# A change to a kernel

A Trainium2 kernel in Tile for eight cores. Each change is traced through the code before it is run; then its result is given, and at the end why.

## The inputs

From the reference program:

~~~python
kernel_name = 'mk_macaron_d1_jaxref_r4_01f609'
_drawn_inputs = setup_float32
def setup_float32(seed: int=0):
    np.random.seed(seed)
    _w = jnp.asarray
    def _L0_attn_setup():
        import jax, jax.numpy as jnp
        import numpy as np
        HEAD_NUM = 16
        NEG_BIG = 1000000.0
        key = jax.random.key(0)
        ks = jax.random.split(key, 5)
        E = 256
        B, S = (1, 1024)
        x = jax.random.normal(ks[0], (B, S, E), dtype=jnp.float32)
        W1 = jax.random.normal(ks[1], (E, 3 * E), dtype=jnp.float32) * (1.0 / np.sqrt(E))
        b1 = jax.random.normal(ks[2], (3 * E,), dtype=jnp.float32) * 0.02
        Wp = jax.random.normal(ks[3], (E, E), dtype=jnp.float32) * (1.0 / np.sqrt(E))
        bp = jax.random.normal(ks[4], (E,), dtype=jnp.float32) * 0.02
        return {'x': x, 'W1': W1, 'b1': b1, 'Wp': Wp, 'bp': bp}
    _L0_attn_in = _L0_attn_setup()
    def _L0_ffn_setup():
        import jax, jax.numpy as jnp
        import numpy as np
        NUM_EXPERTS = 8
        EXPERT_CAPACITY = 2.0
        key = jax.random.key(0)
        k1, k2, k3, k4 = jax.random.split(key, 4)
        B, T, C, H, E = (4, 1024, 256, 1024, NUM_EXPERTS)
        x = jax.random.normal(k1, (B, T, C), jnp.float32)
        gate_w = jax.random.normal(k2, (C, E), jnp.float32) * 0.02
        w1 = jax.random.normal(k3, (E, C, H), jnp.float32) * 0.02
        w2 = jax.random.normal(k4, (E, H, C), jnp.float32) * 0.02
        return {'x': x, 'gate_w': gate_w, 'w1': w1, 'w2': w2}
    _L0_ffn_in = _L0_ffn_setup()
    _d = {'L0_attn_x': _L0_attn_in['x'], 'L0_attn_W1': _L0_attn_in['W1'], 'L0_attn_b1': _L0_attn_in['b1'], 'L0_attn_Wp': _L0_attn_in['Wp'], 'L0_attn_bp': _L0_attn_in['bp'], 'L0_ffn_gate_w': _L0_ffn_in['gate_w'], 'L0_ffn_w1': _L0_ffn_in['w1'], 'L0_ffn_w2': _L0_ffn_in['w2']}
    _x0 = _d['L0_attn_x']
    _d['L0_attn_x'] = jax.random.normal(jax.random.fold_in(jax.random.key(0), 1), (4, 1024, 256), dtype=_x0.dtype)
    del _x0
    return _d
def setup_float32(seed=0):
    import zlib
    import numpy as np
    out = dict(_drawn_inputs(seed))
    spreads = {}
    factors = {'L0_attn_bp': 2.937}
    for name, (base, spread) in spreads.items():
        noise = np.random.default_rng([zlib.crc32(name.encode()), seed]).standard_normal(out[name].shape)
        drawn = base * np.exp(spread * noise) if base else spread * noise
        out[name] = jnp.asarray(drawn.astype(out[name].dtype))
    for name, factor in factors.items():
        out[name] = (out[name] * factor).astype(out[name].dtype)
    return out
def setup_inputs():
    return {k: jnp.asarray(v).astype(jnp.bfloat16) for k, v in setup_float32(0).items()}
~~~

## The kernel

This version passes the check below. Parts that the changes do not touch are left out, as marked.

~~~python
import numpy as np
import ml_dtypes
import concourse.bass as bass
import concourse.tile as tile
from concourse import mybir
from concourse.libnrt import (
    PhysicalAddress,
    get_dma_mask_from_physical,
    logical_to_physical_core_id,
)
BF = mybir.dt.bfloat16
F32 = mybir.dt.float32
ALU = mybir.AluOpType
ACTF = mybir.ActivationFunctionType
AX = mybir.AxisListType
ET = mybir.EngineType
GROUPS = [list(range(8))]
NT = 8
TT = 1024
NPASS = 5
SAFE = 70.0
def input_shard_spec():
    return {
        "L0_attn_x": (("core_a", "core_b"), None, None),
        "L0_attn_W1": (None, "hbm"),
        "L0_attn_b1": ("hbm",),
        "L0_ffn_w1": ("hbm", None, None),
        "L0_ffn_w2": ("hbm", None, None),
    }
def kernel(tc, ins, outs):
# ... lines 31 to 35 left out
    work = st.enter_context(tc.sbuf_pool(name="work", bufs=1))
    dpool = st.enter_context(tc.tile_pool(name="dram", bufs=1, space=bass.MemoryType.DRAM))
    psp = st.enter_context(tc.psum_pool(name="psum", bufs=1))
    PS = psp.tile([128, 4096], F32, name="PS")
    def bank(k, n=512):
        return PS[:, 512 * k:512 * k + n]
    def bankb(k):
        return PS[:, 512 * k:512 * k + 512].bitcast(BF)
    P = np.arange(128)
    eye = np.eye(128)
    tab1 = np.concatenate([eye, np.ones((128, 128))], axis=1)
    tab2 = np.concatenate([(P[:, None] < P[None, :]) * 1.0 - 256.0 * eye, (P[:, None] <= P[None, :]) * 1.0,
                           np.tile(np.arange(256) - 256.0, (128, 1)),
# ... lines 49 to 53 left out
    fcols = [P[:, None] - 256.0, P[:, None] - 128.0, np.full((128, 1), 1e-5),
             (P[:, None] // 16 == np.arange(8)[None, :]) * 1.0,
             np.tile(thr0, (128, 1)), np.tile(np.diff(thr0, prepend=0.0), (128, 1))]
    steps = np.concatenate([np.concatenate([np.full(15, 1.0), jj]) / 16.0 ** k for k in range(1, NPASS)])
    fcols += [np.tile(steps, (128, 1)), np.tile(steps * 2.0 ** -15, (128, 1)),
              1.0 * P[:, None], np.tile(128.0 * np.arange(8), (128, 1)), np.tile(jj, (128, 1)), np.tile(jj - 16.0, (128, 1))]
    def table(eng, arrs, dt, npdt, name):
        arr = np.ascontiguousarray(arrs.astype(npdt))
        t = const.tile(list(arr.shape), dt, name=name)
        eng.dma_start(out=t[:], in_=nc.inline_tensor(arr, name="tab_" + name)[:])
        return t
    nc.scalar.preload_act_table_set("natural_log_exp_and_others")
    hv = nc.vector.partition_id() % 2
    wz = const.tile([128, 512], BF, name="wz")
    nc.vector.memset(wz[:], 0.0)
    nc.vector.memset(wz[:, bass.ds(hv, 1)], 0.0)
    xb = const.tile([128, NT, 256], BF, name="xb")
    xsrc = ins["L0_attn_x"][0].rearrange("(i p) c -> p i c", p=128)
    def loadx(eng, k):
        eng.dma_start(out=xb[:, 2 * k:2 * k + 2, :], in_=xsrc[:, 2 * k:2 * k + 2, :])
# ... lines 74 to 78 left out
    gw = const.tile([128, 2, 8], BF, name="gw")
# ... lines 80 to 82 left out
    identb, onesb = cb1[:, 0:128], cb1[:, 128:256]
# ... lines 84 to 91 left out
    NST = (NPASS - 1) * 31
    o_ = 43 + 2 * NST
    p_c, i128_c, iota_c, iotam_c = cf[:, o_:o_ + 1], cf[:, o_ + 1:o_ + 9], cf[:, o_ + 9:o_ + 25], cf[:, o_ + 25:o_ + 41]
    idx = const.tile([128, 4, 32], mybir.dt.uint16, name="idx")
    nc.gpsimd.memset(idx[:], 0)
    idxt = const.tile([128, 3, 66], mybir.dt.uint16, name="idxt")
    nc.gpsimd.memset(idxt[:], 0)
    yTs = []
    for e in range(3):
        y_ = const.tile([128, 258, 2], BF, name=f"yT{e}")
        nc.gpsimd.memset(y_[:, 256:258, :], 0.0)
        yTs.append(y_)
    xnT = const.tile([128, TT, 2], BF, name="xnT")
    step_c = [cf[:, 43 + q * NST:43 + (q + 1) * NST].rearrange("p (k j) -> p k j", j=31) for q in range(2)]
    w1s, w2s = [], []
    for e in range(4):
        a = const.tile([128, 2, 1024], BF, name=f"w1_{e}")
        nc.sync.dma_start(out=a[:], in_=ins["L0_ffn_w1"][e].rearrange("(c p) h -> p c h", p=128))
        b = const.tile([128, 8, 256], BF, name=f"w2_{e}")
# ... lines 111 to 113 left out
    wa = const.tile([128, 2, 384], BF, name="wa")
# ... lines 115 to 118 left out
    wp = const.tile([128, 2, 256], BF, name="wp")
# ... lines 120 to 122 left out
    brow = const.tile([1, 640], BF, name="brow")
    nc.sync.dma_start(out=brow[:, 0:384], in_=ins["L0_attn_b1"].rearrange("(o n) -> o n", o=1))
    nc.sync.dma_start(out=brow[:, 384:640], in_=ins["L0_attn_bp"].rearrange("(o n) -> o n", o=1))
    fin = const.tile([128, 4, 8, 256], BF, name="fin")
    nc.gpsimd.memset(fin[:], 0.0)
    recv1 = const.tile([128, NT, 256], BF, name="recv1")
    recv2 = const.tile([128, TT], BF, name="recv2")
    recv3 = const.tile([128, 4, 256], BF, name="recv3")
    cc = st.enter_context(tc.collective(
        replica_groups=GROUPS, shared_outs=[fin[:], recv1[:], recv2[:], recv3[:]], sems=12))
    def peer(arm, rank):
        base = arm.logical - arm.logical % 8
        phys = logical_to_physical_core_id(base + rank, arm.node_id_4)
        return PhysicalAddress.from_phys(phys), get_dma_mask_from_physical(arm.pa.phys, phys)
    def send(items):
        for arm in tc.SwitchCoreId([ET.Pool]):
            pa, mask = peer(arm, (arm.logical % 8) ^ 1)
            for dst, src, slot in items:
                cc.remote_dma(dst, src, remote_sem=cc.sems[slot], pid=pa.pnc, routing_id=pa.rid, dma_engine_mask=mask)
    def recv_wait(items):
        for arm in tc.SwitchCoreId([ET.Pool]):
            pa, mask = peer(arm, (arm.logical % 8) ^ 1)
            for dst, slot in items:
                cc.wait_inc(cc.sems[slot], bin(mask).count("1"), acquire=[dst])
    wav = wa.rearrange("p c (h t d) -> p c h t d", h=8, t=3)
    brv = brow[:, 0:384].rearrange("p (h t d) -> p h t d", h=8, t=3)
    wqk = const.tile([128, 2, 2, 128], BF, name="wqk")
    bqr = const.tile([1, 2, 128], BF, name="bqr")
    for t in range(2):
        for c in range(2):
            nc.gpsimd.tensor_copy(out=wqk[:, c, t].rearrange("p (h d) -> p h d", h=8), in_=wav[:, c, :, t, :])
        nc.gpsimd.tensor_copy(out=bqr[:, t].rearrange("p (h d) -> p h d", h=8), in_=brv[:, :, t, :])
    bqk = const.tile([128, 2], F32, name="bqk")
    bvb = const.tile([128, 128], F32, name="bvb")
    bpb = const.tile([128, 256], F32, name="bpb")
    gsum = const.tile([128, 8], F32, name="gsum")
    class Banks:
        def __init__(self, ks):
            self.ks, self.n = ks, 0
        def next(self):
            self.n += 1
            return self.ks[(self.n - 1) % len(self.ks)]
    def stats(srcs, stt, i0, n):
        for k in range(n):
            nc.vector.bn_stats(out=stt[:, i0 + k, :], in_=srcs[k])
    def ln_scalars(stt, i0, n, nm, between=None):
        s = stt[:, i0:i0 + n, :]
        t = work.tile([128, 7, n], F32, tag=f"ln{nm}", name="ln_t")
# ... lines 171 to 183 left out
    def gate_logits(wb, src_b, tb):
        pg = bank(wb.next(), 64).rearrange("p (i e) -> p i e", e=8)
        xT = work.tile([128, 2, TT], BF, tag="xT", name="xT")
        for hf in range(2):
            o = 512 * hf
            ps = [bankb(k)[:, 0:512] for k in tb[hf]]
            for c in range(2):
                for i in range(4):
                    nc.tensor.transpose(ps[c][:, i * 128:(i + 1) * 128], src_b(4 * hf + i)[:, c * 128:(c + 1) * 128], identb)
                if hf == 1 and c == 1:
                    nc.vector.tensor_copy(out=xT[:, c, o:o + 512], in_=ps[c])
                else:
                    nc.scalar.copy(out=xT[:, c, o:o + 512], in_=ps[c])
        for i in range(NT):
            for c in range(2):
# ... lines 199 to 201 left out
    def gate(pg, mean, rs):
        u = work.tile([128, NT, 8], F32, tag="g_u", name="g_u")
        lg = work.tile([128, NT, 8], F32, tag="g_l", name="g_l")
        mx = work.tile([128, NT], F32, tag="g_m", name="g_m")
        sme = work.tile([128, NT], F32, tag="g_s", name="g_s")
        p = work.tile([128, NT, 4], F32, tag="p", name="p")
        B8 = [128, NT, 8]
        nc.vector.tensor_tensor(out=u[:], in0=mean.unsqueeze(2).to_broadcast(B8),
                                in1=gsum[:].unsqueeze(1).to_broadcast(B8), op=ALU.mult)
        nc.vector.tensor_tensor(out=u[:], in0=pg, in1=u[:], op=ALU.subtract)
        nc.vector.tensor_reduce(out=mx[:], in_=u[:], axis=AX.X, op=ALU.max)
        nc.vector.tensor_tensor(out=u[:], in0=u[:], in1=mx[:].unsqueeze(2).to_broadcast(B8), op=ALU.subtract)
        nc.vector.tensor_tensor(out=lg[:], in0=u[:], in1=rs.unsqueeze(2).to_broadcast(B8), op=ALU.mult)
        ex = nc.scalar.activation(out=lg[:], in_=lg[:], func=ACTF.Exp)
        nc.vector.tensor_reduce(out=sme[:], in_=lg[:], axis=AX.X, op=ALU.add)
        nc.vector.reciprocal(out=sme[:], in_=sme[:])
        nc.vector.tensor_tensor(out=p[:], in0=lg[:, :, bass.ds(hv * 4, 4)],
                                in1=sme[:].unsqueeze(2).to_broadcast([128, NT, 4]), op=ALU.mult)
        with tc.issue_after(ex.ins):
            nc.scalar.preload_act_table(ACTF.Gelu)
        return p
    def transposed(k, b, xn):
        ps = bankb(k)[:, 512 * (b % 2):512 * (b % 2) + 512].rearrange("p (c n) -> p c n", c=2)
        for r in range(2):
            for c in range(2):
                nc.tensor.transpose(ps[:, c, r * 128:(r + 1) * 128], xn[:, 2 * b + r, c * 128:(c + 1) * 128], identb)
        nc.scalar.copy(out=xnT[:, b * 256:(b + 1) * 256, :].rearrange("p n c -> p c n"), in_=ps)
    def search(wb, p, xn):
        with tc.manual_schedule(engines={ET.PE, ET.DVE}):
            return search_(wb, p, xn)
    def search_(wb, p, xn):
        lo = work.tile([128, 4], F32, tag="lo", name="lo")
        hi = work.tile([128, 4], F32, tag="hi", name="hi")
        T = work.tile([128, 4, NPASS - 1, 32], F32, tag="T", name="T")
        G3 = [128, NT, 16]
        def cnt(e):
            return bank(wb.ks[e // 2])[:, 16 * (e % 2):16 * (e % 2) + 16]
        def choose(k, e):
            sl = work.tile([128, 16], F32, tag=f"sl{e}", name="sl")
            nc.vector.scalar_tensor_tensor(out=sl[:], in0=cnt(e), scalar=256.0,
                                           in1=dthr_c if k == 1 else T[:, e, k - 2, 0:16], op0=ALU.is_ge, op1=ALU.mult,
                                           accum_out=lo[:, e:e + 1] if k == NPASS else T[:, e, k - 1, 0:1])
        def widths(e):
            nc.vector.scalar_tensor_tensor(out=T[:, e, :, 1:32], in0=step_c[0], scalar=T[:, e, 0, 0:1],
                                           in1=step_c[1], op0=ALU.mult, op1=ALU.max)
        def mask(k, e, ind):
            pe_ = p[:, :, e:e + 1].to_broadcast(G3)
            if k == 0:
                nc.vector.tensor_tensor(out=ind, in0=pe_, in1=thr_c.unsqueeze(1).to_broadcast(G3), op=ALU.is_ge)
            else:
                nc.vector.scalar_tensor_tensor(out=ind, in0=pe_, scalar=T[:, e, k - 1, 0:1],
                                               in1=T[:, e, k - 1, 16:32].unsqueeze(1).to_broadcast(G3),
                                               op0=ALU.subtract, op1=ALU.is_ge)
        for k in range(NPASS + 1):
            for g in ((0, 1), (2, 3)):
# ... lines 257 to 262 left out
                if k < NPASS:
                    ind = work.tile([128, NT, 2, 16], BF, tag=f"ind{g[0]}", name="ind", bufs=2)
# ... lines 265 to 267 left out
                    for i in range(NT):
                        nc.tensor.matmul(cg, lhsT=onesb, rhs=ind[:, i].rearrange("p a b -> p (a b)"),
                                         start=(i == 0), stop=(i == NT - 1))
                    n = 2 * k + g[0] // 2
                    if n in (3, 5, 6, 8):
                        transposed(wb.ks[2], (3, 5, 6, 8).index(n), xn)
                    else:
                        warm(wb.ks[3], 1)
                    warm(wb.ks[3], 1, 448 if n < 3 else 192)
        nc.vector.tensor_tensor(out=hi[:], in0=lo[:], in1=T[:, :, NPASS - 2, 1], op=ALU.add)
        return lo, hi
    def positions(wb, p, lo, hi):
        E8 = [128, NT, 4]
        mk = work.tile([128, NT, 2, 4], BF, tag="mk", name="mk")
        mm = work.tile([128, NT, 4], BF, tag="mm", name="mm")
        nc.vector.tensor_tensor(out=mm[:], in0=p[:], in1=lo[:].unsqueeze(1).to_broadcast(E8), op=ALU.is_ge)
        nc.vector.tensor_tensor(out=mk[:, :, 0, :], in0=p[:], in1=hi[:].unsqueeze(1).to_broadcast(E8), op=ALU.is_ge)
        nc.vector.tensor_tensor(out=mk[:, :, 1, :], in0=mm[:], in1=mk[:, :, 0, :], op=ALU.subtract)
        pos = bank(wb.ks[0], 64).rearrange("p (a b c) -> p a b c", a=NT, b=2)
        nc.tensor.matmul(pos.rearrange("p a b c -> p (a b c)"), lhsT=posw,
                         rhs=mk[:].rearrange("p a b c -> p (a b c)"), start=True, stop=False, skip_group_check=True)
        for i in range(NT):
            n = NT - 1 - i
            if n:
                nc.tensor.matmul(pos[:, i + 1:].rearrange("p a b c -> p a (b c)"), lhsT=onesb,
                                 rhs=mk[:, i].rearrange("p b c -> p (b c)").unsqueeze(1).to_broadcast([128, n, 8]),
                                 start=False, stop=False, skip_group_check=True)
            nc.tensor.matmul(pos[:, :, 1, :], lhsT=onesb, rhs=mk[:, i, 0, :].unsqueeze(1).to_broadcast([128, NT, 4]),
                             start=False, stop=(i == NT - 1), skip_group_check=True)
        pa = work.tile([128, NT, 4], F32, tag="pa", name="pa")
        posf = work.tile([128, NT, 4], F32, tag="posf", name="posf")
        nc.vector.tensor_copy(out=pa[:], in_=pos[:, :, 0, :])
        nc.vector.tensor_tensor(out=posf[:], in0=pos[:, :, 1, :], in1=pa[:], op=ALU.min)
        return posf
    def slot_digits(posf):
        ps_ = work.tile([128, 3, NT, 4], mybir.dt.int32, tag="posi", name="posi")
        nc.vector.tensor_copy(out=ps_[:, 0], in_=posf[:])
        nc.vector.tensor_scalar(out=ps_[:, 1], in0=ps_[:, 0], scalar1=15, scalar2=None, op0=ALU.bitwise_and)
        nc.vector.tensor_scalar(out=ps_[:, 2], in0=ps_[:, 0], scalar1=4, scalar2=None, op0=ALU.arith_shift_right)
        return ps_
    def slots_cat(ps_, pcat, order):
        if order is None:
            nc.scalar.copy(out=pcat[:, 0].rearrange("p e i -> p i e"), in_=ps_[:])
        else:
            for k in range(2):
                nc.vector.tensor_copy(out=pcat[:, 0, :, 4 * k:4 * k + 4].rearrange("p e i -> p i e"),
                                      in_=ps_[:, bass.ds(order[k], 4), :])
    def weights_cat(p, order):
        pcat = work.tile([128, 2, 4, NT], BF, tag="pcat", name="pcat")
        if order is None:
            nc.scalar.mul(out=pcat[:, 1].rearrange("p e i -> p i e"), in_=p[:], mul=0.5)
        else:
            for k in range(2):
                nc.vector.tensor_scalar(out=pcat[:, 1, :, 4 * k:4 * k + 4].rearrange("p e i -> p i e"),
                                        in0=p[:, bass.ds(order[k], 4), :], scalar1=0.5, scalar2=None, op0=ALU.mult)
        return pcat
    last = {}
    def warm(k, n, cols=512):
        for _ in range(n):
            nc.tensor.matmul(bank(k, cols), lhsT=identb, rhs=wz[:, 0:cols], start=True, stop=True, skip_group_check=True)
    def experts(wb, accs, xn, p, posf, pcat, nm, order):
        sels, selts, ys, hs, wqs, gs = {}, {}, {}, {}, {}, {}
        U32 = mybir.dt.uint32
        rows = dpool.tile([64, 128], BF, name=f"rows_{nm}")
        prs2 = {}
        def ROWS():
            slots_cat(posf, pcat, order)
            pst = bankb(wb.next())
            nc.tensor.transpose(pst[0:64, 0:128], pcat[:].rearrange("p w e i -> p (w e i)"), identb)
            rs_ = work.tile([64, 128], BF, tag="rowsb", name="rowsb")
            nc.scalar.copy(out=rs_[:], in_=pst[0:64, 0:128])
            nc.sync.dma_start(out=rows[:], in_=rs_[:])
            rv = rows[:].rearrange("(w e i) t -> w e (i t)", w=2, e=4)
            for e in range(3, 4):
                prs = work.tile([128, 2, TT], BF, tag="prs", name="prs")
                nc.sync.dma_start(out=prs[:], in_=rv[:, e, :].partition_broadcast(128))
                prs2[e] = prs
        def G0():
            sel = work.tile([128, NT, 256], BF, tag="sel", name="sel")
            xg = [bank(wb.next(), 256) for _ in range(2)]
            for i in range(NT):
                nc.vector.tensor_scalar(out=sel[:, i, :], in0=iot, scalar1=posf[:, i, 0:1], scalar2=None, op0=ALU.is_equal)
                for c in range(2):
                    nc.tensor.matmul(xg[c], lhsT=xn[:, i, c * 128:(c + 1) * 128], rhs=sel[:, i, :],
                                     start=(i == 0), stop=(i == NT - 1))
            xs = work.tile([128, 2, 256], BF, tag="xs0", name="xs")
            nc.scalar.copy(out=xs[:, 0, :], in_=xg[0])
            nc.vector.tensor_copy(out=xs[:, 1, :], in_=xg[1])
            sels[0] = xs.rearrange("p c n -> p n c")
        def G(e):
            G3 = [128, NT, 16]
            a = work.tile(G3, BF, tag="oha", name="oha", bufs=2)
            b0 = work.tile(G3, BF, tag="ohb", name="ohb", bufs=2)
            nv = 3 if e < 3 else 2
            b = work.tile([128, NT, 3, 16], BF, tag="ohv", name="ohv", bufs=2)
            nc.vector.tensor_tensor(out=b0[:], in0=pos[:, 2, :, e:e + 1].to_broadcast(G3),
                                    in1=iotam_c.unsqueeze(1).to_broadcast(G3), op=ALU.is_equal)
            nc.vector.tensor_tensor(out=a[:], in0=pos[:, 1, :, e:e + 1].to_broadcast(G3),
                                    in1=iota_c.unsqueeze(1).to_broadcast(G3), op=ALU.is_equal)
            v0 = 0
            if e > 0:
                nc.scalar.mul(out=b[:, :, 0, :], in_=b0[:], mul=p_c)
                nc.vector.tensor_tensor(out=b[:, :, 1, :], in0=b0[:], in1=i128_c.unsqueeze(2).to_broadcast(G3), op=ALU.mult)
            else:
                v0 = 2
            if e < 3:
                nc.vector.tensor_tensor(out=b[:, :, 2, :], in0=b0[:], in1=p[:, :, e:e + 1].to_broadcast(G3), op=ALU.mult)
            ar = work.tile([128, NT, 8, 16], BF, tag="ohr", name="ohr")
            nc.vector.tensor_copy(out=ar[:], in_=a[:].unsqueeze(2).to_broadcast([128, NT, 8, 16]))
            pi = bank(wb.next(), 48)
            for i in range(NT):
                nc.tensor.matmul(pi[:, 16 * v0:16 * nv], lhsT=ar[:, i].rearrange("p g q -> p (g q)"),
                                 rhs=b[:, i, v0:nv].rearrange("p v c -> p (v c)"), start=(i == 0), stop=(i == NT - 1))
            if e > 0:
                with nc.allow_low_precision(reason="a sum of two small integers, exact"):
                    nc.vector.tensor_reduce(out=idx[:, e, 0:16], in_=pi[:, 0:32].rearrange("p (v c) -> p c v", v=2),
                                            axis=AX.X, op=ALU.add)
                xs = work.tile([128, 258, 2], BF, tag=f"xs{e}", name="xs")
                nc.gpsimd.indirect_copy(xs[:].rearrange("p n c -> p (n c)").bitcast(U32), xnT[:].rearrange("p n c -> p (n c)").bitcast(U32),
                                        idx[:, e, 0:17], i_know_this_is_slow=True)
                sels[e] = xs
            if e < 3:
                wq = work.tile([16, 16, 16], BF, tag="wq", name="wq", bufs=3)
                nc.vector.tensor_tensor(out=wq[:], in0=pi[0:16, 32:48].unsqueeze(2).to_broadcast([16, 16, 16]), in1=spread_c, op=ALU.mult)
                wqs[e] = wq
        def INV():
            val = work.tile([128, 3, NT], F32, tag="val", name="val")
            for k in range(2):
                src = posf[:, 4 * k:4 * k + 4, 0:3] if order is None else posf[:, bass.ds(order[k], 4), 0:3]
                nc.vector.tensor_scalar(out=val[:, :, 4 * k:4 * k + 4].rearrange("p e i -> p i e"), in0=src, scalar1=256.0,
                                        scalar2=256.0, op0=ALU.add, op1=ALU.min)
            vg = work.tile([128, 3, NT, 8], BF, tag="vg", name="vg")
            V4 = [128, 3, NT, 8]
            nc.vector.tensor_tensor(out=vg[:], in0=val[:].unsqueeze(3).to_broadcast(V4),
                                    in1=hm_c.unsqueeze(1).unsqueeze(1).to_broadcast(V4), op=ALU.mult)
            pv_ = bank(wb.next(), 192)
            nc.tensor.matmul(pv_, lhsT=wrap_c, rhs=vg[:].rearrange("p e i g -> p (e i g)"), start=True, stop=True)
            nc.vector.tensor_copy(out=idxt[:, :, 0:64], in_=pv_.rearrange("p (e c) -> p e c", e=3))
        def YT(e):
            pw = bank(wb.next(), 256)
            nc.tensor.matmul(pw, lhsT=onesb[0:16, :], rhs=wqs[e][:].rearrange("p c q -> p (c q)"), start=True, stop=True)
            wr = work.tile([128, 256], BF, tag="wr", name="wr", bufs=2)
            nc.scalar.copy(out=wr[:], in_=pw)
            py = bank(wb.next()).rearrange("p (c n) -> p c n", c=2)
            for c in range(2):
                for ht in range(8):
                    nc.tensor.matmul(py[:, c, :], lhsT=w2s[e][:, ht, c * 128:(c + 1) * 128], rhs=hs[e][:, ht, :],
                                     start=(ht == 0), stop=(ht == 7))
            yt = yTs[e]
            nc.vector.tensor_tensor(out=yt[:, 0:256, :].rearrange("p n c -> p c n"), in0=py,
                                    in1=wr[:].unsqueeze(1).to_broadcast([128, 2, 256]), op=ALU.mult)
            g = work.tile([128, 2, 1032], BF, tag=f"big{e}", name="g")
            for hf in range(2):
                nc.gpsimd.indirect_copy(g[:, hf].bitcast(U32), yt[:].rearrange("p n c -> p (n c)").bitcast(U32),
                                        idxt[:, e, 32 * hf:32 * hf + 33], i_know_this_is_slow=True)
            gs[e] = g
        def T(e):
            for i in range(NT):
                g = gs[e][:, i // 4, 0:1024].rearrange("p (n c) -> p n c", c=2)
                for c in range(2):
                    o = (i % 2) * 256 + c * 128
                    nc.tensor.matmul(bank(accs[i // 2])[:, o:o + 128], lhsT=g[:, (i % 4) * 128:(i % 4 + 1) * 128, c], rhs=identb,
                                     start=(e == 0 and i % 2 == 0 and c == 0), stop=False, skip_group_check=True)
        def PR(e):
            selt = work.tile([128, 2, TT], BF, tag="selt3", name="selt")
            for jt in range(2):
                nc.vector.scalar_tensor_tensor(out=selt[:, jt, :], in0=prs2[e][:, 0, :], scalar=jt_c[jt], in1=prs2[e][:, 1, :],
                                               op0=ALU.is_equal, op1=ALU.mult)
            selts[e] = selt
        def H(e, qs=range(4)):
            xs = sels[e]
            if e not in hs:
                hs[e] = work.tile([128, 8, 256], BF, tag="h", name="h", bufs=2)
            h = hs[e]
            for q in qs:
                ph = bank(wb.next()).rearrange("p (c n) -> p c n", c=2)
                for r in range(2):
                    ht = 2 * q + r
                    for c in range(2):
                        nc.tensor.matmul(ph[:, r, :], lhsT=w1s[e][:, c, ht * 128:(ht + 1) * 128], rhs=xs[:, 0:256, c],
                                         start=(c == 0), stop=(c == 1))
                last["gelu"] = nc.scalar.activation(out=h[:, 2 * q:2 * q + 2, :], in_=ph, func=ACTF.Gelu)
        def Y(e):
            y = work.tile([128, 2, 256], BF, tag=f"y{e}", name="y")
            for jt in range(2):
                py = bank(wb.next(), 256)
                for ht in range(8):
                    nc.tensor.matmul(py, lhsT=hs[e][:, ht, jt * 128:(jt + 1) * 128], rhs=w2s[e][:, ht, :],
                                     start=(ht == 0), stop=(ht == 7))
                nc.scalar.copy(out=y[:, jt, :], in_=py)
            ys[e] = y
        def S(e):
            for b in range(4):
                for r in range(2):
                    i = 2 * b + r
                    for jt in range(2):
                        nc.tensor.matmul(bank(accs[b])[:, r * 256:(r + 1) * 256], lhsT=selts[e][:, jt, i * 128:(i + 1) * 128],
                                         rhs=ys[e][:, jt, :], start=False,
                                         stop=(e == 3 and jt == 1), skip_group_check=True)
        with tc.manual_schedule(engines={ET.PE}):
            warm(wb.ks[3], 3)
            G0()
            pos = slot_digits(posf)
            H(0, (0, 1))
            G(1)
            INV()
            H(0, (2, 3))
            G(2)
            ROWS()
            G(0)
            H(1)
            G(3)
            YT(0)
            H(2)
            YT(1)
            T(0)
            H(3)
            PR(3)
            YT(2)
            T(1)
            Y(3)
            T(2)
            S(3)
    def ident_add(k, src, start=False, stop=False):
        nc.tensor.matmul(bank(k), lhsT=identb, rhs=src, start=start, stop=stop, skip_group_check=True)
    def two(t, b):
        return t[:, 2 * b:2 * b + 2, :].rearrange("p a b -> p (a b)")
    accs = [0, 1, 2, 6]
    wb = Banks([3, 4, 5, 7])
    part1 = const.tile([128, NT, 256], BF, name="part1")
    x1f = const.tile([128, NT, 256], F32, name="x1f")
    stt = work.tile([128, NT, 6], F32, tag="stt", name="stt")
    stats([xb[:, i, :] for i in range(NT)], stt, 0, NT)
    with tc.manual_schedule(engines={ET.PE}):
        for _ in range(3):
            nc.tensor.matmul(bank(6), lhsT=wz[:, 0:128], rhs=wz[:], start=True, stop=True, skip_group_check=True)
        pg = gate_logits(wb, lambda i: xb[:, i, :], ((0, 1), (4, 5)))
        pgs = bank(wb.next(), 8)
        for c in range(2):
            nc.tensor.matmul(pgs, lhsT=onesb, rhs=gw[:, c, :], start=(c == 0), stop=(c == 1))
        warm(6, 14)
    nc.scalar.copy(out=gsum[:], in_=pgs)
    mean, rs = ln_scalars(stt, 0, NT, "a")
    p = gate(pg, mean, rs)
    xn = work.tile([128, NT, 256], BF, tag="xn", name="xn")
    nmr = work.tile([128, NT], F32, tag="nmr", name="nmr")
    nc.gpsimd.tensor_tensor(out=nmr[:], in0=mean, in1=rs, op=ALU.mult)
    nc.gpsimd.tensor_scalar(out=nmr[:], in0=nmr[:], scalar1=-1.0, scalar2=None, op0=ALU.mult)
    for i in range(NT):
        nc.scalar.activation(out=xn[:, i, :], in_=xb[:, i, :], func=ACTF.Identity, scale=rs[:, i:i + 1], bias=nmr[:, i:i + 1])
    pcat = weights_cat(p, None)
    lo, hi = search(wb, p, xn)
    with tc.manual_schedule(engines={ET.PE}):
        pos = positions(wb, p, lo, hi)
        experts(wb, accs, xn, p, pos, pcat, "a", None)
    with tc.issue_after(last["gelu"].ins):
        nc.scalar.preload_act_table_set("natural_log_exp_and_others")
    for b in range(4):
        if b % 2 == 0:
            nc.scalar.copy(out=two(part1, b), in_=bank(accs[b]))
        else:
            nc.vector.tensor_copy(out=two(part1, b), in_=bank(accs[b]))
        ident_add(accs[b], two(xb, b))
    send([(recv1[:, 2 * b:2 * b + 2, :], part1[:, 2 * b:2 * b + 2, :], b) for b in range(4)])
    ps = bank(wb.next())
    for k in range(2):
        nc.tensor.matmul(ps[:, k:k + 1], lhsT=bqr[:, k], rhs=onesb[0:1, 0:1], start=True, stop=True)
    nc.tensor.matmul(ps[:, 64:192], lhsT=onesb[0:1, :], rhs=brv[:, :, 2, :], start=True, stop=True)
    nc.tensor.matmul(ps[:, 256:512], lhsT=onesb[0:1, :], rhs=brow[:, 384:640], start=True, stop=True)
    nc.vector.tensor_copy(out=bqk[:], in_=ps[:, 0:2])
    nc.vector.tensor_copy(out=bvb[:], in_=ps[:, 64:192])
    nc.scalar.copy(out=bpb[:], in_=ps[:, 256:512])
    xn = work.tile([128, NT, 256], BF, tag="xn", name="xn")
    xT = work.tile([128, 2, TT], BF, tag="xT", name="xT")
    qT = const.tile([128, TT], BF, name="qT")
    kT = const.tile([128, TT], BF, name="kT")
    kp = const.tile([128, 8, TT], BF, name="kp")
    va = const.tile([128, NT, 8, 17], BF, name="va")
    nc.gpsimd.memset(va[:, :, :, 16:17], 1.0)
    recv_wait([(recv1[:, 2 * b:2 * b + 2, :], b) for b in range(4)])
    stt = work.tile([128, NT, 6], F32, tag="stt", name="stt")
    def acct(i):
        return bank(accs[i // 2])[:, (i % 2) * 256:(i % 2 + 1) * 256]
    lnt = work.tile([128, 2, 7, 4], F32, tag="lnb", name="lnb")
    def ln_half(hf):
        g = stt[:, 4 * hf:4 * hf + 4, :]
        df, v, v2, lr, mean, sm, nm = (lnt[:, hf, k] for k in range(7))
        nc.vector.tensor_tensor(out=df, in0=g[:, :, 1], in1=g[:, :, 4], op=ALU.subtract)
        nc.vector.tensor_tensor(out=v, in0=g[:, :, 2], in1=g[:, :, 5], op=ALU.add)
        nc.vector.tensor_tensor(out=sm, in0=g[:, :, 1], in1=g[:, :, 4], op=ALU.add)
        nc.vector.scalar_tensor_tensor(out=df, in0=df, scalar=64.0, in1=df, op0=ALU.mult, op1=ALU.mult)
        nc.vector.tensor_scalar(out=mean, in0=sm, scalar1=0.5, scalar2=None, op0=ALU.mult)
        nc.vector.tensor_tensor(out=v2, in0=v, in1=df, op=ALU.add)
        nc.scalar.activation(out=lr, in_=v2, func=ACTF.Ln, bias=eps_c, scale=1.0 / 256)
        nc.scalar.activation(out=lr, in_=lr, func=ACTF.Exp, scale=-0.5)
    def ln_bias(hf):
        nc.vector.scalar_tensor_tensor(out=lnt[:, hf, 6], in0=lnt[:, hf, 4], scalar=-1.0, in1=lnt[:, hf, 3], op0=ALU.mult, op1=ALU.mult)
    def xsrc_(i):
        return x1f[:, i, :] if i < 6 else acct(i)
    def xn_v(i):
        hf, k = divmod(i, 4)
        nc.vector.tensor_scalar(out=xn[:, i, :], in0=xsrc_(i), scalar1=lnt[:, hf, 4, k:k + 1],
                                scalar2=lnt[:, hf, 3, k:k + 1], op0=ALU.subtract, op1=ALU.mult)
    def xn_s(i):
        hf, k = divmod(i, 4)
        nc.scalar.activation(out=xn[:, i, :], in_=xsrc_(i), func=ACTF.Identity,
                             scale=lnt[:, hf, 3, k:k + 1], bias=lnt[:, hf, 6, k:k + 1])
    def tr(hf, order):
        ps = [bankb(3 + c)[:, 0:512] for c in range(2)]
        for i in order:
            for c in range(2):
                nc.tensor.transpose(ps[c][:, i * 128:(i + 1) * 128], xn[:, 4 * hf + i, c * 128:(c + 1) * 128], identb)
        return ps
    def tr_ev(hf, ps):
        o = 512 * hf
        for c in range(2):
            if c == 0 and hf == 1:
                nc.vector.tensor_copy(out=xT[:, c, o:o + 512], in_=ps[c])
            else:
                nc.scalar.copy(out=xT[:, c, o:o + 512], in_=ps[c])
    def qk_mm(hf, t, k):
        ps = bank(k)
        for c in range(2):
            nc.tensor.matmul(ps, lhsT=wqk[:, c, t], rhs=xT[:, c, hf * 512:hf * 512 + 512], start=(c == 0), stop=(c == 1))
        return ps
    def v_mm(hf, k):
        ps = bank(k).rearrange("p (i n) -> p i n", i=4)
        for i in range(4):
            for c in range(2):
                nc.tensor.matmul(ps[:, i, :], lhsT=xT[:, c, (4 * hf + i) * 128:(4 * hf + i + 1) * 128],
                                 rhs=wav[:, c, :, 2, :], start=(c == 0), stop=(c == 1))
        return ps
    def v_ev(hf, ps):
        nc.vector.tensor_tensor(out=va[:, 4 * hf:4 * hf + 4, :, 0:16], in0=ps.rearrange("p i (h d) -> p i h d", h=8),
                                in1=bvb[:].rearrange("p (h d) -> p h d", h=8).unsqueeze(1).to_broadcast([128, 4, 8, 16]), op=ALU.add)
    chunks = [(0, 0, 10, range(0, 4)), (0, 10, 21, range(4, 6)), (0, 21, 28, range(6, 7)), (0, 28, 36, range(7, 8))]
    for h in range(1, 8):
        chunks += [(h, 0, 12, range(0, 4)), (h, 12, 24, range(4, 6)), (h, 24, 36, range(6, 8))]
    NCH = len(chunks)
# ... lines 607 to 609 left out
    def kp_make(h):
        nc.vector.tensor_scalar(out=kp[:, h, :], in0=kT[:], scalar1=hm_c[:, h:h + 1], scalar2=None, op0=ALU.mult)
    def scores(n, first=0):
        h, b0, b1, _ = chunks[n]
        if b0 == 0 and h not in pts:
            pts[h] = work.tile([128, 36, 128], BF, tag="pT", name="pT", bufs=2)
        k0 = 0 if n % 2 == 0 else 3
        sp = PS[:, 512 * k0:512 * k0 + 128 * (b1 - b0)].rearrange("p (n q) -> p n q", q=128)
        for m in range(b0, b1):
            qt, i = blocks[m]
            nc.tensor.matmul(sp[:, m - b0, :], lhsT=kp[:, h, i * 128:(i + 1) * 128], rhs=qT[:, qt * 128:(qt + 1) * 128],
                             start=True, stop=True)
        nc.scalar.activation(out=pts[h][:, b0:b1, :], in_=sp, func=ACTF.Exp, scale=0.25)
    def tri_mask(n):
        h, b0, b1, _ = chunks[n]
        for m in range(b0, b1):
            if blocks[m][0] == blocks[m][1]:
                nc.vector.tensor_tensor(out=pts[h][:, m, :], in0=pts[h][:, m, :], in1=tri, op=ALU.mult)
    def k_ev(hf, ps):
        o = 512 * hf
        nc.vector.tensor_scalar(out=kp[:, 0, o:o + 512], in0=ps, scalar1=bqk[:, 1:2], scalar2=hm_c[:, 0:1], op0=ALU.add, op1=ALU.mult)
    def kt_ev(hf, ps):
        o = 512 * hf
        nc.vector.tensor_scalar(out=kT[:, o:o + 512], in0=ps, scalar1=bqk[:, 1:2], scalar2=None, op0=ALU.add)
    def q_ev(hf, ps):
        o = 512 * hf
        nc.scalar.activation(out=qT[:, o:o + 512], in_=ps, func=ACTF.Identity, bias=bqk[:, 0:1])
    with tc.manual_schedule(engines={ET.PE, ET.Activation, ET.DVE}):
        for b in range(2):
            ident_add(accs[b], two(recv1, b), stop=True)
            stats([acct(2 * b), acct(2 * b + 1)], stt, 2 * b, 2)
            nc.scalar.copy(out=two(x1f, b), in_=bank(accs[b]))
        ident_add(accs[2], two(recv1, 2), stop=True)
        ident_add(accs[3], two(recv1, 3), stop=True)
        ln_half(0)
        warm(7, 9)
# ... lines 646 to 650 left out
        xn_v(2)
        nc.scalar.copy(out=two(x1f, 2), in_=bank(accs[2]))
        stats([acct(6), acct(7)], stt, 6, 2)
        t0 = tr(0, (0, 3, 1, 2))
# ... lines 655 to 674 left out
        tri_mask(0)
        nc.scalar.copy(out=two(x1f, 3), in_=bank(accs[3]))
        v0 = v_mm(0, 7)
        v_ev(0, v0)
        scores(1)
        v1 = v_mm(1, 6)
# ... lines 681 to 683 left out
    xhi = const.tile([128, NT, 256], BF, name="xhi")
    xlo = const.tile([128, NT, 256], BF, name="xlo")
    for b in range(4):
        v = x1f[:, 2 * b:2 * b + 2, :]
        nc.gpsimd.tensor_tensor(out=v, in0=v, in1=bpb[:].unsqueeze(1).to_broadcast([128, 2, 256]), op=ALU.add)
        nc.gpsimd.tensor_copy(out=xhi[:, 2 * b:2 * b + 2, :], in_=v)
        nc.gpsimd.tensor_tensor(out=xlo[:, 2 * b:2 * b + 2, :], in0=v, in1=xhi[:, 2 * b:2 * b + 2, :], op=ALU.subtract)
    av = const.tile([128, NT, 128], BF, name="av")
    aT = const.tile([128, TT], BF, name="aT")
    accc = [3, 4, 5, 7]
    sq = work.tile([128, 2, 1032], BF, tag="big0", name="sq")
    hmb = const.tile([128, 8], BF, name="hmb")
    flg = const.tile([1, 1], mybir.dt.int32, name="flg")
# ... lines 697 to 699 left out
    n2 = work.tile([128, 2, 8], BF, name="n2")
    n8 = work.tile([8, 4], F32, name="n8")
    f8 = work.tile([8, 1], BF, name="f8")
    def guard(step):
        if step == 0:
            pn = bank(7)[:, 256:384].rearrange("p (t i h) -> p t i h", t=2, h=8)
            for t in range(2):
                for i in range(NT):
                    nc.tensor.matmul(pn[:, t, i, :], lhsT=sq[:, t, i * 128:(i + 1) * 128], rhs=hmb[:], start=True, stop=True)
            nc.vector.tensor_reduce(out=n2[:], in_=pn.rearrange("p t i h -> p t h i"), axis=AX.X, op=ALU.max)
        elif step == 1:
# ... lines 711 to 715 left out
            nc.vector.tensor_scalar(out=f8[:], in0=n8[:, 2:3], scalar1=(4.0 * SAFE) ** 2, scalar2=None, op0=ALU.is_gt)
        else:
            pn = bank(7)[0:1, 250:251]
            nc.tensor.matmul(pn, lhsT=f8[:], rhs=onesb[0:8, 0:1], start=True, stop=True)
            nc.vector.tensor_scalar(out=flg[:], in0=pn, scalar1=0.5, scalar2=None, op0=ALU.is_gt)
    def exact(tiles, kp_o):
        with tc.For_i(0, 8, 1) as h:
            for qt in tiles:
                n = (qt + 1) * 128
                s_ = PS[:, 0:n]
                for c in range(0, n, 512):
                    nc.tensor.matmul(PS[:, c:min(n, c + 512)], lhsT=qT[:, qt * 128:n], rhs=kp[:, bass.ds(h, 1), c:min(n, c + 512)].rearrange("p o n -> p (o n)"),
                                     start=True, stop=True)
                d = PS[:, qt * 128:n]
                nc.vector.tensor_tensor(out=d, in0=d, in1=low, op=ALU.mult)
                nc.vector.tensor_tensor(out=d, in0=d, in1=hide, op=ALU.add)
                m = work.tile([128, 2], F32, tag="xm", name="xm", bufs=2)
                nc.vector.tensor_reduce(out=m[:, 0:1], in_=s_, axis=AX.X, op=ALU.max)
                nc.vector.tensor_scalar(out=m[:, 1:2], in0=m[:, 0:1], scalar1=-0.25, scalar2=None, op0=ALU.mult)
                w_ = work.tile([128, 2, 1032], BF, tag="big1", name="xw")[:, 0]
# ... lines 736 to 739 left out
                wt = work.tile([128, 2, 1032], BF, tag="big2", name="xt")[:, 0]
# ... lines 741 to 747 left out
    with tc.manual_schedule(engines={ET.PE}):
        def po_(h):
            return bank(7 if h % 2 == 0 else 6, 136).rearrange("p (q d) -> p q d", d=17)
        def pv(n):
            h, b0, b1, done = chunks[n]
            po, pT = po_(h), pts[h]
            for qt in done:
                for i in range(qt + 1):
                    nc.tensor.matmul(po[:, qt, :], lhsT=pT[:, bidx[(qt, i)], :], rhs=va[:, i, h, :],
                                     start=(i == 0), stop=(i == qt))
            if h == 7:
                norm(h, done[0], done[-1] + 1)
            elif b1 == 36:
                norm(h, 0, NT)
        def norm(h, q0, q1):
            po = po_(h)
            rc = work.tile([128, NT], F32, tag="rc", name="rc", bufs=2)
            nc.vector.reciprocal(out=rc[:, q0:q1], in_=po[:, q0:q1, 16])
            nc.vector.tensor_tensor(out=av[:, q0:q1, h * 16:(h + 1) * 16], in0=po[:, q0:q1, 0:16],
                                    in1=rc[:, q0:q1].unsqueeze(2).to_broadcast([128, q1 - q0, 16]), op=ALU.mult)
        def at(hf, k):
            ps = bankb(k)[:, 0:512]
            for i in range(4):
                nc.tensor.transpose(ps[:, i * 128:(i + 1) * 128], av[:, 4 * hf + i, :], identb)
            o = hf * 512
            if hf == 0:
                nc.scalar.copy(out=aT[:, o:o + 512], in_=ps)
            else:
                nc.vector.tensor_copy(out=aT[:, o:o + 512], in_=ps)
            send([(recv2[:, o:o + 512], aT[:, o:o + 512], 4 + hf)])
        def resid(b):
            ident_add(accc[b], two(xhi, b), start=True)
            ident_add(accc[b], two(xlo, b))
        def wpo(b, src, c, stop):
            for r in range(2):
                i = 2 * b + r
                nc.tensor.matmul(bank(accc[b])[:, r * 256:(r + 1) * 256], lhsT=src[:, i * 128:(i + 1) * 128], rhs=wp[:, c, :],
                                 start=False, stop=stop, skip_group_check=True)
# ... lines 786 to 798 left out
        accs = accc
        wb = Banks([0, 1, 2, 6])
        x2f = x1f
        x2b = part1
        part2 = const.tile([128, 4, 256], BF, name="part2")
        mine = const.tile([128, 4, 256], BF, name="mine")
        stt = work.tile([128, NT, 6], F32, tag="stt", name="stt")
        def rw(k):
            recv_wait([(recv2[:, 512 * k:512 * k + 512], 4 + k)])
        def fin2(b):
            wpo(b, recv2, 1, True)
            nc.scalar.copy(out=two(x2b, b), in_=bank(accs[b]))
            stats([bank(accs[b])[:, r * 256:(r + 1) * 256] for r in range(2)], stt, 2 * b, 2)
        xT = work.tile([128, 2, TT], BF, tag="xT", name="xT")
        pg = bank(6, 64).rearrange("p (i e) -> p i e", e=8)
        def gtr(hf, ks):
            ps = [bankb(k)[:, 0:512] for k in ks]
            for i in range(4):
                for c in range(2):
                    nc.tensor.transpose(ps[c][:, i * 128:(i + 1) * 128], x2b[:, 4 * hf + i, c * 128:(c + 1) * 128], identb)
            return ps
        def glog(hf):
            for i in range(4 * hf, 4 * hf + 4):
                for c in range(2):
                    nc.tensor.matmul(pg[:, i, :], lhsT=xT[:, c, i * 128:(i + 1) * 128], rhs=gw[:, c, :],
                                     start=(c == 0), stop=(c == 1))
        def st_(b):
            stats([bank(accs[b])[:, r * 256:(r + 1) * 256] for r in range(2)], stt, 2 * b, 2)
        def cp_(b):
            nc.scalar.copy(out=two(x2b, b), in_=bank(accs[b]))
        resid(0)
        resid(1)
        with tc.manual_schedule(engines={ET.DVE, ET.Activation}):
# ... lines 832 to 870 left out
    xn = work.tile([128, NT, 256], BF, tag="xn", name="xn")
    nmr = work.tile([128, NT], F32, tag="nmr", name="nmr")
# ... lines 873 to 879 left out
    order = [4 - hv * 4, hv * 4]
    pcat = weights_cat(p, order)
    lo, hi = search(wb, p, xn)
    for b in range(4):
        nc.scalar.copy(out=two(x2f, b), in_=bank(accs[b]))
    with tc.manual_schedule(engines={ET.PE}):
        pos = positions(wb, p, lo, hi)
        experts(wb, accs, xn, p, pos, pcat, "c", order)
    nc.scalar.copy(out=two(part2, 0), in_=bank(accs[0]))
# ... lines 889 to 919 left out
~~~

## The check

Each version is built for the chip and then run in the instruction-level simulator with its race detector on. The run must end, and the outputs must be finite and agree with the reference within bounds. A version can fail by a data race, a semaphore race, a deadlock, NaN or inf, wrong values, a read of memory that it has not written, or a refusal by the build. The simulator fills memory that was never written with NaN and refuses most reads of bytes that still belong to an earlier tile. Tile gives a tile its slot at its first write; tiles of one tag take their slots in the order in which the code first writes them, while other ready work may be reordered; a deadlock over slots is found when the kernel is built.

## Change 1, to the kernel above

~~~diff
--- before.py
+++ after.py
@@ -325,7 +325,7 @@
     def warm(k, n, cols=512):
         for _ in range(n):
             nc.tensor.matmul(bank(k, cols), lhsT=identb, rhs=wz[:, 0:cols], start=True, stop=True, skip_group_check=True)
-    def experts(wb, accs, xn, p, posf, pcat, nm, order):
+    def experts(wb, accs, xn, p, posf, pcat, nm, order, mid=None):
         sels, selts, ys, hs, wqs, gs = {}, {}, {}, {}, {}, {}
         U32 = mybir.dt.uint32
         rows = dpool.tile([64, 128], BF, name=f"rows_{nm}")
@@ -352,7 +352,7 @@
                                      start=(i == 0), stop=(i == NT - 1))
             xs = work.tile([128, 2, 256], BF, tag="xs0", name="xs")
             nc.scalar.copy(out=xs[:, 0, :], in_=xg[0])
-            nc.vector.tensor_copy(out=xs[:, 1, :], in_=xg[1])
+            nc.scalar.copy(out=xs[:, 1, :], in_=xg[1])
             sels[0] = xs.rearrange("p c n -> p n c")
         def G(e):
             G3 = [128, NT, 16]
@@ -466,16 +466,17 @@
                                          stop=(e == 3 and jt == 1), skip_group_check=True)
         with tc.manual_schedule(engines={ET.PE}):
             warm(wb.ks[3], 3)
-            G0()
-            pos = slot_digits(posf)
+            with tc.manual_schedule(engines={ET.DVE}):
+                G0()
+                pos = slot_digits(posf)
+                G(1)
             H(0, (0, 1))
-            G(1)
             INV()
             H(0, (2, 3))
             G(2)
+            H(1)
+            G(0)
             ROWS()
-            G(0)
-            H(1)
             G(3)
             YT(0)
             H(2)
@@ -486,12 +487,23 @@
             YT(2)
             T(1)
             Y(3)
+            if mid:
+                mid()
             T(2)
             S(3)
     def ident_add(k, src, start=False, stop=False):
         nc.tensor.matmul(bank(k), lhsT=identb, rhs=src, start=start, stop=stop, skip_group_check=True)
     def two(t, b):
         return t[:, 2 * b:2 * b + 2, :].rearrange("p a b -> p (a b)")
+    def attn_biases():
+        ps = bank(wb.next())
+        for k in range(2):
+            nc.tensor.matmul(ps[:, k:k + 1], lhsT=bqr[:, k], rhs=onesb[0:1, 0:1], start=True, stop=True)
+        nc.tensor.matmul(ps[:, 64:192], lhsT=onesb[0:1, :], rhs=brv[:, :, 2, :], start=True, stop=True)
+        nc.tensor.matmul(ps[:, 256:512], lhsT=onesb[0:1, :], rhs=brow[:, 384:640], start=True, stop=True)
+        nc.vector.tensor_copy(out=bqk[:], in_=ps[:, 0:2])
+        nc.vector.tensor_copy(out=bvb[:], in_=ps[:, 64:192])
+        nc.scalar.copy(out=bpb[:], in_=ps[:, 256:512])
     accs = [0, 1, 2, 6]
     wb = Banks([3, 4, 5, 7])
     part1 = const.tile([128, NT, 256], BF, name="part1")
@@ -519,7 +531,7 @@
     lo, hi = search(wb, p, xn)
     with tc.manual_schedule(engines={ET.PE}):
         pos = positions(wb, p, lo, hi)
-        experts(wb, accs, xn, p, pos, pcat, "a", None)
+        experts(wb, accs, xn, p, pos, pcat, "a", None, attn_biases)
     with tc.issue_after(last["gelu"].ins):
         nc.scalar.preload_act_table_set("natural_log_exp_and_others")
     for b in range(4):
@@ -529,14 +541,6 @@
             nc.vector.tensor_copy(out=two(part1, b), in_=bank(accs[b]))
         ident_add(accs[b], two(xb, b))
     send([(recv1[:, 2 * b:2 * b + 2, :], part1[:, 2 * b:2 * b + 2, :], b) for b in range(4)])
-    ps = bank(wb.next())
-    for k in range(2):
-        nc.tensor.matmul(ps[:, k:k + 1], lhsT=bqr[:, k], rhs=onesb[0:1, 0:1], start=True, stop=True)
-    nc.tensor.matmul(ps[:, 64:192], lhsT=onesb[0:1, :], rhs=brv[:, :, 2, :], start=True, stop=True)
-    nc.tensor.matmul(ps[:, 256:512], lhsT=onesb[0:1, :], rhs=brow[:, 384:640], start=True, stop=True)
-    nc.vector.tensor_copy(out=bqk[:], in_=ps[:, 0:2])
-    nc.vector.tensor_copy(out=bvb[:], in_=ps[:, 64:192])
-    nc.scalar.copy(out=bpb[:], in_=ps[:, 256:512])
     xn = work.tile([128, NT, 256], BF, tag="xn", name="xn")
     xT = work.tile([128, 2, TT], BF, tag="xT", name="xT")
     qT = const.tile([128, TT], BF, name="qT")
~~~

### Trace

1. Hunks in order.
 - `experts` gains `mid=None`.
 - In `G0`, the copy of `xg[1]` into `xs[:, 1, :]` (tag `xs0`) goes from DVE to ScalarE.
 - `G0`, `slot_digits` and `G(1)` are wrapped in a nested DVE manual schedule, and `G(1)` goes ahead of `H(0, (0, 1))`. The order `ROWS, G(0), H(1)` becomes `H(1), G(0), ROWS`. Tags touched include `sel`, `posi`, `oha/ohb/ohv/ohr`, `wq`, `h`, `rowsb`, `prs`, and the rotating banks.
 - `mid()` is called between `Y(3)` and `T(2)`.
 - `attn_biases` is defined: one `wb` bank, with `bqk`, `bvb`, `bpb` written.
 - The first call passes it. The block after `send` is removed.

2. The copy of `xg[1]`. `nc.scalar.copy(out=xs[:, 1, :], in_=xg[1])` has a PSUM fp32 source and an SBUF bf16 output of shape [128, 256], the same form as the line above it. ScalarE may read PSUM. The two sources lie in different banks and a single engine now reads both. `sels[0] = xs.rearrange("p c n -> p n c")` is read by `xs[:, 0:256, c]` in `H(0)`, after both copies in code, so Tile orders it.

3. Do names survive the wrapping? `pos = slot_digits(posf)` inside a `with` is still a local of `experts`; `G` reads it as a closure at `pos[:, 2, :, e:e + 1]`, and `G(1)` follows the assignment. `slot_digits` returns [128, 3, NT, 4], so indices 1 and 2 exist. Nesting a DVE block in a PE block has a precedent in the printed code: `manual_schedule(engines={ET.DVE, ET.Activation})` stands inside the PE block that holds `resid(0)`.

4. Can the fixed PE and DVE orders close a cycle? PE order: 3 `warm`, 16 `G0` matmuls, 8 `pi` matmuls, then `H(0)`. DVE order: 8 `sel` writes, three digit ops, `b0`, `a`, the two `b` products, `ar`, then `tensor_reduce` into `idx[:, 1, 0:16]`, then `wq`.
 - Trip i=0: `sel[:, 0]` needs only `posf`; the matmuls of trip 0 need it. Trip 7 is the same. The digit ops need no PE.
 - The `pi` matmuls need `ar` and `b`; `b[:, :, 0]` comes from `nc.scalar.mul`, which needs `b0` from DVE. On ScalarE that op may stand before or after the two `xs` copies; those need only the `G0` matmuls, which precede `pi` on PE.
 - The reduce and `wq` need `pi`, and `pi` needs nothing later on DVE. `H(0)` needs the `xs` copies.

 Every arrow points backward in both lists, so no cycle arises here.

5. Bank rotation in the first call, `[3, 4, 5, 7]`. With `gate_logits` taking one (its printed `wb.next()`; later lines are left out) and `pgs` one, the count stands at 2 if no unseen line takes more. The sequence is then: G0 5, 7; G(1) 3; H0 4, 5; INV 7; H0 3, 4; G(2) 5; H(1) 7, 3, 4, 5; G(0) 7; ROWS 3; G(3) 4; YT(0) 5, 7; H(2) 3, 4, 5, 7; YT(1) 3, 4; H(3) 5, 7, 3, 4; YT(2) 5, 7; Y(3) 3, 4; `mid` 5.
 - `G(1)` reuses bank 3, where `positions` left `pos`. Its readers are the copy to `pa` and the `min` into `posf`, and every `sel` write needs `posf`, so they finish before the `pi` matmuls can start.
 - `H(0)` q2 takes bank 3 again after the reduce and `wq` of `G(1)`; both are emitted earlier and wait only on `pi`.
 - A different starting count shifts the labels only: each user emits all readers of its bank before the next `wb.next()`, so Tile has the reader to wait for.

6. Do pool slots follow the new order?
 - `oha/ohb/ohv` (2 slots) and `ohr` (1): G runs 1, 2, 0, 3 before and after; each `ohr` release is the previous `pi` matmuls, earlier on PE.
 - `h` (2): H(0) and H(1) take both; H(2) needs the slot of `hs[0]`, last read by `YT(0)`, which comes before `H(2)`. H(3) needs `hs[1]`, last read in `YT(1)`, also before.
 - `wq` (3): wqs 1, 2, 0. `YT(0)` still follows `G(0)`. In the second call the first `wq` waits on an old `YT`, long since issued.

 There is no wait on a later first write.

7. Does `H(1)` before `G(0)` lack an input? It reads `sels[1]`, from `indirect_copy` on `idx[:, 1, 0:17]` and `xnT`. Column 16 comes from the initial memset, 0..15 from `G(1)`. `xnT` is filled by `transposed` in `search`: n in (3, 5, 6, 8) gives blocks 0 to 3, all 1024 columns. GpSimd needs nothing from `G(0)` or `ROWS`, so PE waiting at `H(1)` is released.

8. `ROWS` later. It writes `pcat[:, 0]`, transposes [128, 64] into `pst[0:64, 0:128]`, stores `rows`, loads `prs`. The only reader is `PR(3)`, which comes after `H(3)`; `prs2[3]` is set by then. The weight half `pcat[:, 1]` was written in `weights_cat`. In the second call the `order` slices are DVE copies outside the nested block. Nothing between old and new place reads `pcat`.

9. `attn_biases`. Is `wb` right when called? It is a variable of `kernel`, holding `Banks([3, 4, 5, 7])` during the first call and the same object `experts` received; the rebinding to `[0, 1, 2, 6]` comes later. `T(2)` and `S(3)` take no bank, so the function receives the bank the removed block took. Bank 5 was last used by `pw` of `YT(2)`, whose reader `wr` is emitted before.

10. Could its `start=True` matmuls damage the open sums? The Trainium skill's PSUM page says the first-matmul flag clears bits across the whole bank but only that bank. The open accumulators are in 0, 1, 2, 6; this one is outside them. Within the bank each output (columns 0, 1, 64 to 191, 256 to 511) is a single complete matmul, with nothing to accumulate; cleared bits leave data alone, as that page also states. Output columns fit in 512 fp32.

11. Inputs and readers of the biases. `bqr` is written by GpSimd near the kernel's start from `brow`, loaded by DMA; `brv` is a view of `brow`. PE at `mid` waits for these, and they depend on no expert work. Outputs `bqk`, `bvb`, `bpb` are const tiles; first readers (`q_ev`, `v_ev`, the GpSimd add of `bpb`) all come later in code. The reads from bank 5 on DVE and ScalarE are same-bank reads by two engines; the skill's PSUM page calls that a collision on hardware, but its own wording leaves it to dependencies, and Tile's bank tracker serializes two engines in one bank of a tensor. That closes it, here as for `pi`.

12. The removed block carried no semaphore or remote wait; `send` slots 0 to 3 and `recv_wait` are unchanged. The table preload is tied to the last gelu by `issue_after(last["gelu"].ins)`; the bias copy is a plain copy, and copy is in every table set, so its side of that load is immaterial. Parts of `gate_logits` and `search_` are left out and untouched by the diff.

13. Weighing: no fault was found. The riskiest new access is the `G(1)` `pi` write to bank 3 under the fixed DVE and PE orders; it is closed by `scalar1=posf[:, i, 0:1]` in `G0`, which makes every earlier step depend on the `pos` reads. The forecast is that the build accepts the order and the results agree.

Verdict before the run: it passes the check (chance of passing: 90 in 100).

### Result

The version passed the check.

## Why change 1 passed

A near version deadlocked:

~~~text
concourse.bass_interp.DeadlockException: Deadlock detected!
Tile ohr_614 (needed by I-615, InstTensorCopy from kernel.py::376) is waiting for a slot of tag 'ohr' (without tag= or offset=, a tile's tag is its name) of pool 'work' (bufs=1); all of that tag's slots are held by ohr_564.
Tile ohv_663 (needed by I-666, InstTensorTensor from kernel.py::374) is waiting for a slot of tag 'ohv' (without tag= or offset=, a tile's tag is its name) of pool 'work' (bufs=2); all of that tag's slots are held by ohv_559, ohv_608.
[cut]
~~~

From that version to this one:

~~~diff
--- before.py
+++ after.py
@@ -371,14 +371,12 @@
             else:
                 v0 = 2
-            if e in (0, 2):
+            if e < 3:
                 nc.vector.tensor_tensor(out=b[:, :, 2, :], in0=b0[:], in1=p[:, :, e:e + 1].to_broadcast(G3), op=ALU.mult)
             ar = work.tile([128, NT, 8, 16], BF, tag="ohr", name="ohr")
             nc.vector.tensor_copy(out=ar[:], in_=a[:].unsqueeze(2).to_broadcast([128, NT, 8, 16]))
             pi = bank(wb.next(), 48)
-            def digits(v0, nv):
-                for i in range(NT):
-                    nc.tensor.matmul(pi[:, 16 * v0:16 * nv], lhsT=ar[:, i].rearrange("p g q -> p (g q)"),
-                                     rhs=b[:, i, v0:nv].rearrange("p v c -> p (v c)"), start=(i == 0), stop=(i == NT - 1))
-            digits(v0, 2 if e == 1 else nv)
+            for i in range(NT):
+                nc.tensor.matmul(pi[:, 16 * v0:16 * nv], lhsT=ar[:, i].rearrange("p g q -> p (g q)"),
+                                 rhs=b[:, i, v0:nv].rearrange("p v c -> p (v c)"), start=(i == 0), stop=(i == NT - 1))
             if e > 0:
                 with nc.allow_low_precision(reason="a sum of two small integers, exact"):
@@ -389,8 +387,4 @@
                                         idx[:, e, 0:17], i_know_this_is_slow=True)
                 sels[e] = xs
-            if e == 1:
-                yield
-                nc.vector.tensor_tensor(out=b[:, :, 2, :], in0=b0[:], in1=p[:, :, e:e + 1].to_broadcast(G3), op=ALU.mult)
-                digits(2, 3)
             if e < 3:
                 wq = work.tile([16, 16, 16], BF, tag="wq", name="wq", bufs=3)
@@ -476,15 +470,13 @@
                 G0()
                 pos = slot_digits(posf)
-                g1 = G(1)
-                next(g1)
+                G(1)
             H(0, (0, 1))
             INV()
             H(0, (2, 3))
-            list(G(2))
+            G(2)
             H(1)
-            list(g1)
-            list(G(0))
+            G(0)
             ROWS()
-            list(G(3))
+            G(3)
             YT(0)
             H(2)
~~~

The place where this could most easily have broken is the slots of `ohr` (bufs=1) and `ohv` (bufs=2), because each `G` must release its `ar` before the next `G` can first write its own.

It holds because `G(1)` is one straight run: the single loop `nc.tensor.matmul(pi[:, 16 * v0:16 * nv], lhsT=ar[:, i]...` reads all three products, so `ar` and `b` have their last reader before `G(2)` is written in code. On the fixed PE order those matmuls precede the ones of `G(2)`, so the slots come free.

The near version split this. `G(1)` stopped at `yield`, and `digits(2, 3)`, another reader of `ar` and `b`, ran only at `list(g1)`, after `list(G(2))` and `H(1)`. `G(2)` then took the second `ohv` slot and had to wait for the only `ohr` slot, still needed by matmuls placed later on PE, behind those of `G(2)`. The message fits: `ohr_614` waits for `ohr_564`, `G(2)`'s and `G(1)`'s, and `ohv_663`, `G(0)`'s, waits while `ohv_559` and `ohv_608` hold both slots. The first write of `ohv_663` is at line 374, two lines above the `ar` copy at line 376: that is the `b[:, :, 2, :]` product, which is a first write of `b` only when `e` is 0. The rule comes from the message: a tile waits while all slots of its tag are held. It was found at build, so nothing reaches a chip.

The trace in hindsight. The forecast was right. Step 6 decided it: "each `ohr` release is the previous `pi` matmuls, earlier on PE", the arrow the near version reversed. Recounted: G runs 1, 2, 0, 3; `h` takes two slots and H(2) waits on `YT(0)`; the bank list, from a count of 2, gives `mid` bank 5.

Step 13's "makes every earlier step depend on the `pos` reads" is too wide: the three `warm` matmuls ahead of that write do not depend on them; the `sel` writes do, and so do the `pi` matmuls, through the digits made from `posf`. Step 13 also named that bank 3 write the riskiest access; the near version failed at the slots of step 6 instead.

Step 5's starting count rested on lines left out of `gate_logits`. Its "each user emits all readers of its bank before the next `wb.next()`" is false: `G0` takes both `xg` banks before any read, and `pg` is read in `gate`, after `pgs` has taken its bank. It does no harm, since those readers are still emitted before the rotation of four returns to the bank. The pass settles in the simulator the nested schedule of steps 3 and 4; for the bank shared by two engines in step 11 it shows only that no race was reported.

To carry over. When a helper's calls are reordered or split under a fixed PE order, check for each tag with few slots that the last reader of the old tile stands before the first use of the next tile on that engine.
